# A change to a kernel

A Trainium2 kernel in raw Bass. Each change is traced through the code before it is run; then its result is given, and at the end why.

## The inputs

From the reference program:

~~~python
kernel_name = 'mk_adaln_d1_jaxref_r8_bc00a9'
~~~

The reference program's inputs, by name, type and shape:

~~~text
L0_attn_hidden_states: float32 [8, 512, 128]
L0_attn_Wq: float32 [128, 128]
L0_attn_bq: float32 [128]
L0_attn_Wk: float32 [128, 128]
L0_attn_bk: float32 [128]
L0_attn_Wv: float32 [128, 128]
L0_attn_bv: float32 [128]
L0_attn_Wo: float32 [128, 128]
L0_attn_bo: float32 [128]
L0_attn_rel_emb: float32 [257, 8]
L0_attn_M: float32 [16, 8, 8]
L0_attn_z: float32 [16, 8]
L0_attn_gate_alpha: float32 []
L0_ffn_gate_w: float32 [32, 128]
L0_ffn_gate_bias: float32 [32]
L0_ffn_w_gate: float32 [32, 64, 128]
L0_ffn_w_up: float32 [32, 64, 128]
L0_ffn_w_down: float32 [32, 128, 64]
L0_ffn_sh_gate: float32 [128, 128]
L0_ffn_sh_up: float32 [128, 128]
L0_ffn_sh_down: float32 [128, 128]
L0_c: float32 [8, 128]
L0_wmod: float32 [128, 768]
~~~

## The kernel

This version passes the check below. Parts that the changes do not touch are left out, as marked.

~~~python
from contextlib import ExitStack
import numpy as np
import concourse.bass as bass
from concourse import mybir
F32 = mybir.dt.float32
BF16 = mybir.dt.bfloat16
F32R = mybir.dt.float32r
ALU = mybir.AluOpType
ACT = mybir.ActivationFunctionType
AX_X = mybir.AxisListType.X
P = 128
B, S, D = 8, 512, 128
H, HD = 16, 8
HP = H // 2
KB = S // P
QG = 32
NG = S // QG
MAX_REL = 128
SLOT = 64
PIECES = [(0, 0), (0, 1), (0, 2), (1, 0), (1, 1), (2, 0)]
MROW = HD * len(PIECES)
TW = 2 * S
E, I, G = 32, 64, 8
TOPG, TOPK = 4, 8
BLK = E * I // P
BIG = 3.0e38
SCORE_SCALE = float(1.0 / np.sqrt(np.float32(HD)))
NT = 3
NPAIR = 2
# ... lines 30 to 35 stand in the diff
NGATED = 3
NINNER = 3
# ... lines 38 to 43 stand in the diff
    ctx = ExitStack()
    with ctx:
        def sb(name, shape, dt=F32):
            return ctx.enter_context(nc.sbuf_tensor(name, shape, dt))
        def sem(name):
            return ctx.enter_context(nc.semaphore(name))
        ident = sb("ident", [P, P])
        identb = sb("identb", [P, P], BF16)
        wq, wk, wv, wo = (sb(n, [P, D]) for n in ("wq", "wk", "wv", "wo"))
        bq, bk = sb("bq", [P, 1]), sb("bk", [P, 1])
        bv, bo = sb("bv", [P, D]), sb("bo", [P, 1])
        mod_all = sb("mod_all", [P, 7, B])
        mod_mag = sb("mod_mag", [P, 2, B])
        mz = sb("mz", [P, D + H])
        gate, one_minus_gate = sb("gate", [P, 1]), sb("one_minus_gate", [P, 1])
# ... lines 59 to 74 left out
        x_pre = sb("x_pre", [P, KB, D])
        v_new = x_pre
        mod_pre = sb("mod_pre", [P, 2])
        stats = sb("stats", [P, KB, 6])
        mean_var = sb("mean_var", [P, KB, 2])
        rstd = sb("rstd", [P, KB])
        h_t = sb("h_t", [P, S])
        q_t, k_t = sb("q_t", [P, S]), sb("k_t", [P, S])
        rest = sb("rest", [P, S])
        q_pc, k_pc, far_pc = (sb(n, [P, 3, S], BF16) for n in ("q_pc", "k_pc", "far_pc"))
        q_even, q_odd = sb("q_even", [P, 3, S], BF16), sb("q_odd", [P, 3, S], BF16)
        q_lead = sb("q_lead", [P, HD, S // HD], BF16)
        sigma = sb("sigma", [P, S])
        linear = [sb(n, [P, KB, D]) for n in ("linear_even", "linear_odd")]
        linear_den = sb("linear_den", [P, KB, H])
# ... lines 90 to 97 stand in the diff
        qst = sb("qst", [P, 2, HP, S], BF16)
        qrel = sb("qrel", [P, H, S], BF16)
        probs = sb("probs", [P, 2, H, QU])
        spare = probs[:].rearrange("p a h q -> p (a h q)")
        ctx_t = spare[:, 0:4 * S].rearrange("p (a q) -> p a q", a=4)
        comb_t, attn_t, h2_t = ctx_t[:, 0, :], ctx_t[:, 1, :], ctx_t[:, 3, :]
        h2_nat = spare[:, 2 * S:3 * S].rearrange("p (n d) -> p n d", d=D)
        comb = spare[:, 4 * S:5 * S].rearrange("p (n d) -> p n d", d=D)
        x_res = spare[:, 5 * S:6 * S].rearrange("p (n d) -> p n d", d=D)
        gated = spare[:, 6 * S:9 * S].rearrange("p (a q) -> p a q", a=NGATED)
        silu_g = spare[:, 9 * S:11 * S].rearrange("p (a q) -> p a q", a=2)
        inner = spare[:, 11 * S:14 * S].rearrange("p (a q) -> p a q", a=NINNER)
        y_t = spare[:, 14 * S:15 * S]
        combine_t = sb("combine_t", [3 * E, S], BF16)
        h2_hi, h2_lo = sb("h2_hi", [P, S], F32R), sb("h2_lo", [P, S], F32R)
# ... lines 113 to 143 left out
        ps = ctx.enter_context(nc.psum_tensor("ps", [P, 8, 512], F32))
        bank = [ps[:, n, :] for n in range(8)]
        k_dram = nc.dram_tensor("k_pieces", [2, 3, D, S], BF16, kind="Internal").ap()
        q_dram = nc.dram_tensor("q_pieces", [3, 3, D, S], BF16, kind="Internal").ap()
        max_dram = nc.dram_tensor("max_rows_by_slot", [2, HP, S], BF16, kind="Internal").ap()
# ... lines 149 to 156 left out
        lead_copied, lead_stored, max_stored = sem("lead_copied"), sem("lead_stored"), sem("max_stored")
# ... lines 158 to 167 left out
        content_ready, rel_ready, scores_a, group_maxima, col_max_turned, max_rows_done, max_in = (
            sem(n) for n in ("content_ready", "rel_ready", "scores_a", "group_maxima", "col_max_turned", "max_rows_done", "max_in"))
# ... lines 170 to 177 left out
        logits_done, sigmoid_done, combine_done, combine_turned, combine_t_done = (
            sem(n) for n in ("logits_done", "sigmoid_done", "combine_done", "combine_turned", "combine_t_done"))
# ... lines 180 to 184 left out
        carried = [h_done, x2_done, q_copies_done, stacks_in, content_ready, rel_ready, scores_b, pieces_stored, scores_a,
                   col_max_turned, max_in, exps, pv_done, comb_done, sigma_done, h_turned, far_pieces_done,
                   stored, linear_halves, linear_mm, handed_over, lead_copied, lead_stored,
                   max_stored, inner_done]
# ... lines 189 to 195 left out
        unused = [slice(SLOT * s + MROW, SLOT * (s + 1)) for s in range(2)]
        fills = []
        for s, rows in enumerate(unused):
            own_slot = slice(SLOT * s, SLOT * (s + 1))
            fills += [(qst[own_slot, 1 - s].rearrange("p a q -> p (a q)").bitcast(F32), a["zeros"]),
                      (qst[rows, s].rearrange("p a q -> p (a q)").bitcast(F32), a["zeros"][0:SLOT - MROW])]
            fills += [(qrel[rows, HP * t:HP * (t + 1), :].rearrange("p h q -> p (h q)").bitcast(F32),
                       a["zeros"][0:SLOT - MROW]) for t in range(2)]
            fills += [(dst[rows].rearrange("p a q -> p (a q)").bitcast(F32), a["ones"]) for dst in (kst, kst_far)]
        table_loads = [
            (rel_lead32, a["rel_lead"]), (rel32, a["rel"]), (piece_mask[:], a["piece_mask"]), (wo[:], a["wo"]),
            (w_router[:], a["w_router"]),
            (b_router[:], a["b_router"].partition_broadcast(P)), (sel32[:], a["sel"]),
        ]
        expert_loads = [(wg32, a["wg"]), (wu32, a["wu"]), (wd[:], a["wd"])]
# ... lines 211 to 217 stand in the diff
        ACT_AT = dict(comb=5, attn=8, h2=20, route=23)
        DVE_AT = dict(comb=0, hand=2, residual=11, norm=16, route=26)
        TURN_C = 52
        LEADS = [0] + [2] * 16
# ... lines 222 to 228 stand in the diff
        VALUES = (1, 3, 5, 7)
        POOL_SETS, VEC_SETS = 3, 3
        block = ctx.enter_context(nc.Block())
        @block.sync
        def _(sp):
            def load(pairs, done):
                for dst, src in pairs:
                    sp.dma_start(dst, src).then_inc(done, 16)
            def load_x(b):
                sp.dma_start(x_pre[:], a["x"][bass.ds(b, 1)].rearrange("o (n p) d -> p (o n) d", p=P)
                             ).then_inc(x_in, 16)
            def load_for_output(b):
                sp.wait_ge(pv_done, ONE + NU * (b + 1))
                sp.nop(nofuse=True)
                sp.dma_start(x_res, a["x"][bass.ds(b, 1)].rearrange("o (n p) d -> p (o n) d", p=P)).then_inc(res_in, 16)
            def store_pieces(b, first=False):
                sp.wait_ge(stacks_in, ONE + 16 * N_STACK * b)
                sp.nop(nofuse=True)
# ... lines 247 to 253 left out
                sp.nop(nofuse=True)
                sp.wait_ge(rel_ready, ONE + N_OPS * b)
                sp.dma_start(lead[:].rearrange("p a j -> p (a j)"),
                             lead_dram.rearrange("i (r a) j -> r i (a j)", a=HP)).then_inc(lead_in, 16)
# ... lines 258 to 264 left out
            def load_stacks(b):
                sp.wait_ge(pieces_stored, ONE + 16 * N_STORES * (b + 1))
                sp.nop(nofuse=True)
                sp.wait_ge(scores_b, ONE + KB * NG * b)
                issued = 0
                def issue(dst, src):
                    nonlocal issued
                    sp.dma_start(dst, src).then_inc(stacks_in, 16)
                    issued += 1
                for s in range(2):
                    for r, (pq, _) in enumerate(PIECES):
                        rows = slice(SLOT * s + HD * r, SLOT * s + HD * (r + 1))
                        issue(qst[rows, s], q_dram[0, pq].rearrange("(s d a) q -> s d a q", d=HD, s=2)[s])
                    for r, n, pq, pk in RUNS:
                        rows = slice(SLOT * s + HD * r, SLOT * s + HD * (r + n))
                        for dst, keys in ((kst, k_dram[0]), (kst_far, k_dram[1])):
                            issue(dst[rows].rearrange("p a q -> p (a q)"),
                                  keys[pk:pk + n].rearrange("r (s d a) q -> s r d (a q)", d=HD, s=2)[s])
                        for t in range(2):
                            issue(qrel[rows, HP * t:HP * (t + 1), :].rearrange("p h q -> p (h q)"),
                                  q_dram[1 + s, pq].rearrange("(t d a) q -> t d (a q)", d=HD, t=2)[t].unsqueeze(
# ... lines 286 to 303 stand in the diff
                sp.dma_start(out[bass.ds(b, 1)].rearrange("o (n p) d -> p (o n) d", p=P), x_keep[:]).then_inc(stored, 16)
            load(mod_loads, mod_in)
            load_x(0)
            load(first_loads, first_in)
            load(table_loads, tables_in)
            load(fills, fills_in)
            store_pieces(0, first=True)
# ... lines 311 to 317 stand in the diff
                load_x(b + 1)
# ... lines 319 to 325 stand in the diff
                store_out(t - 1)
            load_for_output(B - 1)
            store_out(B - 2)
            store_out(B - 1)
            sp.wait_ge(stored, ONE + 16 * B)
        @block.gpsimd
        def _(pool):
            for s in carried:
                pool.sem_inc(s, ONE)
            pool.memset(minus_half[:], -0.5).then_inc(pool_set, 1)
            pool.memset(q_even[:], 0.0).then_inc(pool_set, 1)
            pool.memset(q_odd[:], 0.0).then_inc(pool_set, 1)
            def first_norm(b):
                pool.wait_ge(var_done, b + 1)
                pool.tensor_tensor(rstd[:], mean_var[:, :, 1], minus_half[:], ALU.pow).then_inc(rstd_done, 1)
            def query_copies(b):
                pool.wait_ge(q_pieces_done, b + 1)
                pool.nop(nofuse=True)
                pool.wait_ge(pieces_stored, ONE + 16 * N_STORES * b)
                pool.nop(nofuse=True)
                for parity, dst in enumerate((q_even, q_odd)):
                    pool.tensor_copy(dst[:, :, parity:S:2], q_pc[:, :, parity:S:2]).then_inc(q_copies_done, 1)
            def content_operands(b):
                pool.wait_ge(scores_a, ONE + NL * b)
                for part in range(N_OPS):
                    js = slice(part * S // HD // N_OPS, (part + 1) * S // HD // N_OPS)
                    pool.tensor_tensor(content_op[:, js],
                                       q_pc[:, 0, :].rearrange("p (j i) -> p j i", i=HD)[:, js].unsqueeze(2).broadcast_to(
                                           [P, S // HD // N_OPS, HP, HD]),
                                       ownb[:].unsqueeze(1).unsqueeze(3).broadcast_to([P, S // HD // N_OPS, HP, HD]),
                                       ALU.mult).then_inc(content_ready, 1)
            def rel_operands(b):
                pool.wait_ge(lead_in, 16 * (b + 1))
                for part in range(N_OPS):
                    js = slice(part * S // HD // N_OPS, (part + 1) * S // HD // N_OPS)
                    pool.tensor_tensor(rel_op[:, js],
                                       lead[:, :, js].rearrange("p a j -> p j a").unsqueeze(3).broadcast_to(
                                           [P, S // HD // N_OPS, HP, HD]),
                                       ownb[:].unsqueeze(1).unsqueeze(1).broadcast_to([P, S // HD // N_OPS, HP, HD]),
                                       ALU.mult).then_inc(rel_ready, 1)
            def weigh_block(f, n):
                pool.wait_ge(spread_copied, BLK * f + n + 1)
                pool.nop(nofuse=True)
                if n >= NINNER:
                    pool.wait_ge(down_mm, (BLK + 1) * f + n - NINNER + 1)
                    pool.nop(nofuse=True)
# ... lines 372 to 409 left out
        def _(act):
# ... lines 411 to 414 left out
            def turned_h(b):
                act.wait_ge(h_turned, ONE + b + 1)
                act.activation(h_t[:], bank[3], ACT.Identity, bias=mod_pre[:, 0:1],
                               scale=mod_pre[:, 1:2]).then_inc(h_t_done, 1)
            def bias_q(b):
                act.wait_ge(sigma_done, ONE + b)
                act.wait_ge(q_mm, b + 1)
                act.activation(q_t[:], bank[3], ACT.Identity, bias=bq[:]).then_inc(q_biased, 1)
            def bias_k(b):
                act.wait_ge(far_pieces_done, ONE + b)
                act.wait_ge(k_mm, b + 1)
                act.activation(k_t[:], bank[3], ACT.Identity, bias=bk[:]).then_inc(k_biased, 1)
            def copy_lead(b):
                act.wait_ge(q_pieces_done, b + 1)
                act.wait_ge(lead_stored, ONE + 16 * b)
                act.copy(q_lead[:], q_pc[:, 0, :].rearrange("p (j i) -> p i j", i=HD)).then_inc(lead_copied, 1)
            def exp_negative(b):
                act.wait_ge(neg_part_done, b + 1)
                act.activation(sigma[:], sigma[:], ACT.Exp).then_inc(neg_exp_done, 1)
            def copy_combine(b, at):
                act.wait_ge(combine_turned, b + 1)
# ... lines 436 to 442 stand in the diff
                    q0 = QG * (g % UNIT)
                    act.activation(probs[:, u % 2, :, q0:q0 + QG], bank[n % NT].rearrange("p (h q) -> p h q", q=QG),
                                   ACT.Exp, scale=SCORE_SCALE).then_inc(exps, 1)
                    if prepare_next and n == TURN_H:
                        turned_h(b + 1)
                    if prepare_next and n == MM_Q:
                        bias_q(b + 1)
                    if prepare_next and n == MM_K:
                        bias_k(b + 1)
                        copy_lead(b + 1)
                    if prepare_next and n == EXP_NEG:
                        exp_negative(b + 1)
                    if b > 0 and n == TURN_C:
                        copy_combine(b - 1, 3)
            def gate_block(f, n):
# ... lines 458 to 460 left out
                act.activation(silu_g[:, n % 2, :], bank[4], ACT.Silu).then_inc(silu_done, 1)
            def copy_spread(f, n):
# ... lines 463 to 465 left out
                act.copy(spread[:, n % NSPREAD, :], bank[TAIL_BANK]).then_inc(spread_copied, 1)
            def scale_output(f):
                act.wait_ge(kept, 2 * f + 1)
                act.wait_ge(down_mm, (BLK + 1) * (f + 1))
                act.activation(y_t, bank[7], ACT.Identity, scale=mod_y[:, 0:1]).then_inc(y_t_done, 1)
            def after_attend(b, feed, maxima_next):
                act.wait_ge(pv_done, ONE + NU * (b + 1))
                for c in range(2):
                    act.copy(ctx_t[:, c, :], bank[4 + c]).then_inc(ctx_copied_a, 1)
                def steps(h):
                    if h == ACT_AT["comb"]:
                        act.wait_ge(comb_turned, b + 1)
                        act.copy(comb_t, bank[TAIL_BANK]).then_inc(comb_t_done, 1)
                    if h == ACT_AT["attn"]:
                        act.wait_ge(attn_mm, b + 1)
                        act.activation(attn_t, bank[TAIL_BANK], ACT.Identity, bias=mod_post[:, 4:5],
                                       scale=mod_post[:, 0:1]).then_inc(attn_t_done, 1)
                    if h == ACT_AT["h2"]:
                        act.wait_ge(h2_turned, b + 1)
                        act.activation(h2_t, bank[TAIL_BANK], ACT.Identity, bias=mod_post[:, 1:2],
                                       scale=mod_post[:, 2:3]).then_inc(h2_t_done, 1)
                    if h == ACT_AT["route"]:
                        act.wait_ge(logits_done, b + 1)
                        act.activation(score[:], ps[:, TAIL_BANK, 0:KB * E].rearrange("p (n e) -> p n e", e=E),
                                       ACT.Sigmoid).then_inc(sigmoid_done, 1)
# ... lines 491 to 501 left out
                if not maxima_next:
                    copy_combine(b, TAIL_BANK)
# ... lines 504 to 526 left out
        def _(dve):
# ... lines 528 to 537 left out
            def modulation():
                scales, gates = mod_all[:, 1:5:3, :], mod_all[:, 2:6:3, :]
                dve.wait_ge(mod_mm, 1)
                const_link(dve.tensor_copy(mod_all[:, 0:6, :], ps[:, 0, 0:6 * B].rearrange("p (m b) -> p m b", b=B)))
# ... lines 542 to 559 left out
            def variance(link, src, ready):
# ... lines 561 to 563 left out
                dve.nop(nofuse=True)
# ... lines 565 to 575 left out
            def prepare(b, first=False, route_of=None):
# ... lines 577 to 592 left out
                if first:
                    dve.wait_ge(first_in, 16 * len(first_loads))
                    dve.tensor_copy(ownb[:], own[:]).then_inc(masks_ready, 1)
                    dve.tensor_copy(identb[:], ident[:]).then_inc(masks_ready, 1)
# ... lines 597 to 604 left out
                def split(src, pc, done):
                    link(dve.tensor_copy(pc[:, 0, :], src[:]))
                    link(dve.tensor_tensor(rest[:], src[:], pc[:, 0, :], ALU.subtract))
                    link(dve.tensor_copy(pc[:, 1, :], rest[:]))
                    dve.tensor_tensor(pc[:, 2, :], rest[:], pc[:, 1, :], ALU.subtract).then_inc(done, 1)
# ... lines 610 to 618 left out
                dve.wait_ge(scores_a, ONE + NL * b)
                dve.wait_ge(k_biased, b + 1)
                split(k_t, k_pc, k_pieces_done)
                for far in range(2):
                    half = slice(far * S // 2, (far + 1) * S // 2)
                    last = dve.tensor_scalar(k_t[:, half], k_t[:, half], rel_far[:, far:far + 1], None, ALU.add)
# ... lines 625 to 629 left out
                dve.tensor_tensor(v_new[:], bank[3].rearrange("p (n d) -> p n d", d=D),
# ... lines 631 to 633 left out
                for half in range(2):
                    dve.wait_ge(linear_mm, ONE + 2 * b + half + 1)
                    two = ps[:, 3, 0:2 * (D + H)].rearrange("p (n m) -> p n m", m=D + H)
                    den = linear_den[:, 2 * half:2 * half + 2, :]
                    link(dve.tensor_scalar(den, two[:, :, D:D + H], 1e-6, None, ALU.add))
                    link(dve.reciprocal(den, den))
                    link(dve.tensor_scalar(den, den, one_minus_gate[:], None, ALU.mult))
                    dve.tensor_tensor(
                        linear[b % 2][:, 2 * half:2 * half + 2, :].rearrange("p n (h d) -> p n h d", d=HD),
                        two[:, :, 0:D].rearrange("p n (h d) -> p n h d", d=HD),
                        den.unsqueeze(3).broadcast_to([P, 2, H, HD]), ALU.mult).then_inc(linear_halves, 1)
                if count != PREP_LINKS:
                    raise ValueError(f"PREP_LINKS is {count}")
            def hand_over(b):
                dve.wait_ge(v_new_done, b + 1)
                dve.wait_ge(pv_done, ONE + NU * b)
                dve.tensor_copy(v_ones[:, :, :, 0:HD].rearrange("p n h d -> p (n h) d"),
# ... lines 651 to 665 stand in the diff
                dve.wait_ge(silu_done, e + 1)
                dve.wait_ge(up_mm, e + 1)
                if n >= NGATED:
                    dve.wait_ge(inner_done, ONE + BLK * f + n - NGATED + 1)
                dve.tensor_tensor(gated[:, n % NGATED, :], bank[5], silu_g[:, n % 2, :],
                                  ALU.mult).then_inc(gated_done, 1)
            def add_output(f):
                dve.wait_ge(kept, 2 * f + 2)
                dve.wait_ge(y_turned, f + 1)
                dve.tensor_tensor(x_keep[:], bank[OUT_BANK].rearrange("p (n d) -> p n d", d=D), x_keep[:],
                                  ALU.add).then_inc(x2_done, 1)
            def split(b, feed):
                dve.wait_ge(h2_t_done, b + 1)
                if feed:
                    dve.wait_ge(up_mm, (BLK + 1) * b)
# ... lines 681 to 687 left out
            def route(b):
# ... lines 689 to 694 left out
                def rank_groups():
                    dve.wait_ge(sigmoid_done, b + 1)
# ... lines 697 to 707 left out
                    dve.nop(nofuse=True)
# ... lines 709 to 711 left out
                    dve.nop(nofuse=True)
# ... lines 713 to 715 left out
                def choose_experts():
# ... lines 717 to 721 left out
                    dve.nop(nofuse=True)
# ... lines 723 to 725 left out
                    dve.nop(nofuse=True)
# ... lines 727 to 730 left out
                def weigh_experts():
                    link(dve.tensor_tensor(weight[:], score[:], chosen[:], ALU.mult))
                    link(dve.tensor_reduce(weight_sum[:], weight[:], AX_X, ALU.add))
# ... lines 734 to 748 left out
            def after_attend(b, feed, maxima_next):
# ... lines 750 to 755 left out
                def combine_heads():
                    dve.wait_ge(linear_halves, ONE + 2 * (b + 1))
                    dve.wait_ge(ctx_turned, b + 1)
                    local = ps[:, 0:4, :].rearrange("p n (h m) -> p (n h) m", m=32)
# ... lines 760 to 764 left out
                def residual():
                    dve.wait_ge(res_in, 16 * (b + 1))
                    dve.wait_ge(attn_turned, b + 1)
                    dve.tensor_tensor(x1[:], bank[TAIL_BANK].rearrange("p (n d) -> p n d", d=D), x_res,
                                      ALU.add).then_inc(residual_done, 1)
                    dve.wait_ge(residual_done, b + 1)
                def steps(h):
                    if h == DVE_AT["comb"]:
                        combine_heads()
                    if maxima_next and h == DVE_AT["hand"]:
                        hand_over(b + 1)
                    if h == DVE_AT["residual"]:
                        residual()
                        variance(link, x1, var2_done)
                    if h == DVE_AT["norm"]:
                        dve.wait_ge(rstd2_done, b + 1)
                        normalise(x1, h2_nat, h2_done)
                    if not maxima_next and h == DVE_AT["route"]:
                        route(b)
                if feed:
                    dve.wait_ge(kept, 2 * b)
                batch_columns(mod_post, 2, 5, b)
                dve.wait_ge(pv_done, ONE + NU * (b + 1))
                for c in range(2, 4):
                    dve.tensor_copy(ctx_t[:, c, :], bank[4 + c]).then_inc(ctx_copied_v, 1)
# ... lines 790 to 800 stand in the diff
                    steps(3 * k + 2)
                split(b, feed)
                if feed:
                    add_output(b - 1)
                if count != OUT_LINKS:
                    raise ValueError(f"OUT_LINKS is {count}")
            def feed_last(f):
                for n in range(BLK + 1):
                    gate_block(f, n)
                add_output(f)
# ... lines 811 to 818 stand in the diff
                keep(t - 1)
                prepare(t + 1, route_of=t - 1)
                after_attend(t, True, True)
            keep(B - 2)
            route(B - 2)
            after_attend(B - 1, True, False)
            keep(B - 1)
            feed_last(B - 1)
        @block.tensor
        def _(pe):
            pe.wait_ge(silu_c_done, 1)
            for m in range(6):
                last = pe.matmul(ps[:, 0, B * m:B * (m + 1)], wmod[:, D * m:D * (m + 1)], silu_c, start=True, stop=True)
            last.then_inc(mod_mm, 1)
            def turn(dst, src, identity):
                for n in range(KB):
                    last = pe.transpose(dst(n), src(n), identity)
                return last
            def cut(tile, n):
# ... lines 838 to 843 stand in the diff
                pe.matmul(bank[3], w[:], h_t[:], start=True, stop=True).then_inc(done, 1)
            def project_v(b):
                pe.wait_ge(k_biased, b + 1)
                for n in range(KB):
                    last = pe.matmul(cut(bank[3], n), cut(h_t, n), wv[:], start=True, stop=True)
                last.then_inc(v_mm, 1)
            def linear_half(b, half):
                if half == 0:
                    pe.wait_ge(sigma_done, ONE + b + 1)
                    pe.nop(nofuse=True)
                    pe.wait_ge(v_new_done, b + 1)
                else:
                    pe.wait_ge(linear_halves, ONE + 2 * b + 1)
                for n in range(2):
                    last = pe.matmul(ps[:, 3, (D + H) * n:(D + H) * (n + 1)], cut(sigma, 2 * half + n), mz[:],
                                     start=True, stop=True)
                last.then_inc(linear_mm, 1)
            def lead_scores(b, us):
                for u in us:
                    if u % (NL // N_OPS) == 0:
                        part = u // (NL // N_OPS)
                        pe.wait_ge(content_ready, ONE + N_OPS * b + part + 1)
                        pe.nop(nofuse=True)
                        pe.wait_ge(rel_ready, ONE + N_OPS * b + part + 1)
                        pe.nop(nofuse=True)
                    if u == 0:
                        pe.wait_ge(exps, ONE + KB * NG * b)
                        pe.nop(nofuse=True)
                        pe.wait_ge(comb_done, ONE + b)
                        pe.nop(nofuse=True)
                    elif u == 1:
                        pe.wait_ge(linear_halves, ONE + 2 * (b + 1))
                        pe.nop(nofuse=True)
                    else:
                        pe.wait_ge(group_maxima, NL * b + u - NPAIR + 1)
                        pe.nop(nofuse=True)
                    pair = 2 * (u % NPAIR)
                    for s in range(2):
                        rows = slice(SLOT * s, SLOT * (s + 1))
                        pe.matmul(bank[pair + s],
                                  content_op[rows, 2 * u:2 * u + 2].rearrange("p c a i -> p (c a i)"),
                                  k_pc[rows, 0, :], start=True, stop=False, tile_position=(SLOT * s, 0),
                                  skip_group_check=True)
                for u in us:
                    pair = 2 * (u % NPAIR)
                    for c in range(2):
                        j = 2 * u + c
                        t0 = S - 1 - HD * j
                        for s in range(2):
                            rows = slice(SLOT * s, SLOT * (s + 1))
                            last = pe.matmul(ps[SLOT * c:SLOT * (c + 1), pair + s, :],
                                             rel_op[rows, j].rearrange("p a i -> p (a i)"),
# ... lines 896 to 908 stand in the diff
                keys = kst if near(kb, g) else kst_far
                for hp in range(HP):
                    last = pe.matmul(dst.rearrange("p (s a q) -> p a s q", s=2, a=HP)[:, hp], cut(keys[:, hp, :], kb),
                                     qst[:, :, hp, QG * g:QG * (g + 1)], start=(hp == 0),
                                     stop=(hp == HP - 1 and not near(kb, g)), skip_group_check=True)
                by_query = dst.rearrange("p (h q) -> p h q", q=QG)
                for j in range(0, QG if near(kb, g) else 0, 2):
                    q0 = QG * g + j
                    t0 = P * kb - q0 + S - 1
                    last = pe.matmul(by_query[:, :, j:j + 2], rel[:, t0:t0 + P], qrel[:, :, q0:q0 + 2],
# ... lines 919 to 925 stand in the diff
                    if fed is not None:
                        pe.wait_ge(x2_done, ONE + fed)
                        pe.nop(nofuse=True)
                pe.wait_ge(exps, ONE + KB * NG * b + UNIT * (u + 1))
                for c in quarters:
                    for j in range(4):
                        last = pe.matmul(ps[32 * j:32 * (j + 1), 4 + c, QU * half:QU * (half + 1)],
                                         v_ones[:, kb, 4 * c + j, :], probs[:, u % 2, 4 * c + j, :],
                                         start=(u == 0), stop=(kb == KB - 1), tile_position=(0, 32 * j),
                                         skip_group_check=True)
                if 3 in quarters:
                    last.then_inc(pv_done, 1)
            def turn_combine(b, at):
                pe.wait_ge(combine_done, b + 1)
                pe.nop(nofuse=True)
                turn(lambda n: bank[at].bitcast(BF16)[0:3 * E, P * n:P * (n + 1)],
                     lambda n: combine_pc[:, n, :, :].rearrange("p s e -> p (s e)"),
                     identb[:]).then_inc(combine_turned, 1)
# ... lines 944 to 951 stand in the diff
                    if prepare_next and n == TURN_H:
                        turn_h(b + 1)
                    if prepare_next and n == MM_Q:
                        project(b + 1, wq, h_t_done, q_mm)
                    if prepare_next and n == MM_K:
                        project(b + 1, wk, q_biased, k_mm)
                    if prepare_next and n == MM_V:
                        project_v(b + 1)
                    if prepare_next and n == MM_LIN0:
                        linear_half(b + 1, 0)
                    if prepare_next and n == MM_LIN1:
                        linear_half(b + 1, 1)
                    if fed is not None and n == TURN_C:
                        if prepare_next:
                            pe.wait_ge(linear_halves, ONE + 2 * (b + 2))
                            pe.nop(nofuse=True)
# ... lines 968 to 973 left out
            def gate_block(f, n):
# ... lines 975 to 978 left out
                two_part_product(bank[4], wg_hi[:, n, :], wg_lo[:, n, :]).then_inc(gate_mm, 1)
            def up_block(f, n):
                if n >= 1:
                    pe.wait_ge(gated_done, (BLK + 1) * f + n)
                two_part_product(bank[5], wu_hi[:, n, :], wu_lo[:, n, :]).then_inc(up_mm, 1)
            def spread_block(f, n, reader, count):
                pe.wait_ge(reader, count)
                pe.nop(nofuse=True)
                if n >= 1:
                    pe.wait_ge(spread_copied, BLK * f + n)
                    pe.nop(nofuse=True)
                for e in range(2):
                    last = pe.matmul(bank[TAIL_BANK][I * e:I * (e + 1), :],
# ... lines 992 to 994 left out
            def down_block(f, n):
# ... lines 996 to 999 left out
                    pe.wait_ge(gated_done, (BLK + 1) * (f + 1))
                    src = gated[:, n % NGATED, :]
                pe.matmul(bank[7], wd[:, n, :], src, start=(n == 0), stop=(n == BLK)).then_inc(down_mm, 1)
            def turn_output(f):
                pe.wait_ge(y_t_done, f + 1)
                turn(lambda n: cut(bank[OUT_BANK], n), lambda n: cut(y_t, n), ident[:]).then_inc(y_turned, 1)
            def after_attend(b, feed, maxima_next):
                def bank_free(h):
                    spreads = min((h + 1) // 3 - FIRST_BLOCK, BLK)
                    if feed and spreads > 0:
                        pe.nop(nofuse=True)
                        pe.wait_ge(spread_copied, BLK * (b - 1) + spreads)
                        pe.nop(nofuse=True)
                def tail_reader(k):
                    readers = [(PE_AT["comb"], comb_t_done), (PE_AT["attn"], attn_t_done),
# ... lines 1015 to 1020 stand in the diff
                        pe.wait_ge(ctx_copied_a, 2 * b + 2)
                        pe.wait_ge(ctx_copied_v, 2 * b + 2)
                        if maxima_next:
                            pe.nop(nofuse=True)
                            pe.wait_ge(linear_halves, ONE + 2 * (b + 2))
                        if b > 0:
                            pe.nop(nofuse=True)
                            pe.wait_ge(combine_t_done, b)
                        for n in range(KB):
                            for c in range(4):
                                last = pe.transpose(cut(bank[n], c), cut(ctx_t[:, c, :], n), ident[:])
                        last.then_inc(ctx_turned, 1)
                    if h == PE_AT["comb"]:
                        pe.wait_ge(comb_done, ONE + b + 1)
                        bank_free(h)
                        turn(lambda n: cut(bank[TAIL_BANK], n), lambda n: comb[:, n, :], ident[:]).then_inc(comb_turned, 1)
                    if h == PE_AT["attn"]:
                        pe.wait_ge(comb_t_done, b + 1)
                        bank_free(h)
                        pe.matmul(bank[TAIL_BANK], wo[:], comb_t, start=True, stop=True).then_inc(attn_mm, 1)
                    if h == PE_AT["attn_turn"]:
                        pe.wait_ge(attn_t_done, b + 1)
                        bank_free(h)
                        turn(lambda n: cut(bank[TAIL_BANK], n), lambda n: cut(attn_t, n), ident[:]).then_inc(attn_turned, 1)
                    if h == PE_AT["h2"]:
                        pe.wait_ge(h2_done, b + 1)
                        bank_free(h)
                        turn(lambda n: cut(bank[TAIL_BANK], n), lambda n: h2_nat[:, n, :], ident[:]).then_inc(h2_turned, 1)
                    if h == PE_AT["route"]:
                        pe.wait_ge(h2_t_done, b + 1)
                        bank_free(h)
                        for n in range(KB):
                            last = pe.matmul(ps[:, TAIL_BANK, E * n:E * (n + 1)], cut(h2_t, n), w_router[:],
                                             start=True, stop=True)
                        last.then_inc(logits_done, 1)
                for k in range(SLOTS):
                    n = k - FIRST_BLOCK
                    steps(3 * k)
                    leads = range(LEAD_AT[k], LEAD_AT[k + 1]) if maxima_next and k < len(LEADS) else range(0)
                    lead_scores(b + 1, leads)
                    steps(3 * k + 1)
                    if feed and 0 <= n <= BLK:
                        gate_block(b - 1, n)
                        up_block(b - 1, n)
                    if feed and 0 <= n < BLK:
                        spread_block(b - 1, n, *tail_reader(k))
# ... lines 1067 to 1074 stand in the diff
                    bank_free(3 * SLOTS)
                    turn_combine(b, TAIL_BANK)
                if feed:
                    turn_output(b - 1)
                pe.wait_ge(h2_split, b + 1)
            def feed_last(f):
                pe.wait_ge(x2_done, ONE + f)
                pe.nop(nofuse=True)
                for n in range(BLK + 1):
                    gate_block(f, n)
                    up_block(f, n)
                    if n < BLK:
                        spread_block(f, n, combine_t_done, f + 1)
                    if n >= 2:
                        down_block(f, n - 2)
                down_block(f, BLK - 1)
                down_block(f, BLK)
                turn_output(f)
            pe.wait_ge(first_in, 16 * len(first_loads))
            turn_h(0)
            project(0, wq, h_t_done, q_mm)
            project(0, wk, q_biased, k_mm)
            project_v(0)
            linear_half(0, 0)
            linear_half(0, 1)
# ... lines 1100 to 1107 stand in the diff
            pe.wait_ge(experts_in, 16 * len(expert_loads))
            attend(0, True)
            after_attend(0, False, True)
            for t in range(1, B - 1):
                attend(t, True, t - 1)
                after_attend(t, True, True)
            attend(B - 1, False, B - 2)
            after_attend(B - 1, True, False)
            feed_last(B - 1)
def _layouts(v):
    f = np.float32
    t = lambda w: np.ascontiguousarray(np.asarray(w).T)
    by_dim = lambda w: np.asarray(w).reshape(2, HP, HD, -1).transpose(0, 2, 1, 3).reshape(D, -1)
    keys_of = np.clip(np.arange(2)[:, None] - (np.arange(TW) - (S - 1))[None, :], -MAX_REL, MAX_REL) + MAX_REL
    table = np.asarray(v["L0_attn_rel_emb"])[keys_of]
    rel = np.zeros((2, SLOT, TW), f)
    for r in range(len(PIECES)):
        rel[:, HD * r:HD * (r + 1)] = table.transpose(0, 2, 1)
    piece_mask = np.zeros((2, SLOT, 3), f)
# ... lines 1127 to 1130 left out
    rel_far = np.stack([np.tile(np.repeat(np.asarray(v["L0_attn_rel_emb"])[r], HP), 2) for r in (2 * MAX_REL, 0)], 1)
    mz = np.zeros((P, D + H), f)
    for h in range(H):
        rows = slice(SLOT * (h // HP) + h % HP, SLOT * (h // HP + 1), HP)
# ... lines 1135 to 1141 left out
    return {
        "x": np.asarray(v["L0_attn_hidden_states"]), "c": t(v["L0_c"]),
        "rel_lead": np.tile(np.ascontiguousarray(rel_lead.transpose(2, 0, 1)).reshape(SLOT, TW), (2, 1)), "rel_far": rel_far,
# ... lines 1145 to 1155 left out
        "zeros": np.zeros((SLOT, HP * S // 2), f),
        "ones": np.full((SLOT - MROW, HP * S // 2), 0x3F803F80, np.uint32).view(f),
# ... lines 1158 to 1173 left out
~~~

## The check

Each version is built for the chip and then run in the instruction-level simulator with its race detector on. The run must end, and the outputs must be finite and agree with the reference within bounds. A version can fail by a data race, a semaphore race, a deadlock, NaN or inf, wrong values, a read of memory that it has not written, or a refusal by the build. The simulator fills memory that was never written with NaN and refuses most reads of bytes that still belong to an earlier tile.

## Change 1, to the kernel above

~~~diff
--- before.py
+++ after.py
@@ -30,6 +30,7 @@
 QL = 16
 NL = S // QL
 TAIL_BANK, OUT_BANK = 6, 4
+MAX_BANK = (TAIL_BANK, 3)
 UNIT = 8
 NU = KB * NG // UNIT
 QU = QG * UNIT
@@ -38,6 +39,9 @@
 NSPREAD = 2
 ONE = 1
 PREP_LINKS, OUT_LINKS, ROUTE_LINKS = 18, 5, 21
+def tile_of(n):
+    half, rest = divmod(n, KB * NG // 2)
+    return rest // UNIT, half * UNIT + rest % UNIT
 def near(kb, g):
     return abs(kb - g * QG // P) <= 1
 def build(nc, a, out):
@@ -90,8 +94,8 @@
         lead = sb("lead", [P, HP, S // HD], BF16)
         content_op = sb("content_op", [P, S // HD, HP, HD], BF16)
         rel_op = sb("rel_op", [P, S // HD, HP, HD], BF16)
-        col_max = sb("col_max", [P, 2, NL], BF16)
-        max_rows = sb("max_rows", [2 * NL, P], BF16)
+        col_max = sb("col_max", [P, 2, 2, NL // 2], BF16)
+        max_rows = sb("max_rows", [NL, 2, P], BF16)
         v_ones = sb("v_ones", [P, KB, H, 32])
         kst = sb("kst", [P, HP, S], BF16)
         kst_far = sb("kst_far", [P, HP, S], BF16)
@@ -211,7 +215,6 @@
         N_STORES = 5
         RUNS = [(0, 3, 0, 0), (3, 2, 1, 0), (5, 1, 2, 0)]
         N_STACK = 2 * (len(PIECES) + 4 * len(RUNS))
-        N_MAX = 2
         N_OPS = 4
         TURN_H, MM_Q, MM_K, MM_V, EXP_NEG, MM_LIN0, MM_LIN1 = 18, 21, 26, 34, 37, 42, 48
         PE_AT = dict(context=0, comb=5, attn=8, attn_turn=11, h2=20, route=23)
@@ -222,7 +225,7 @@
         LEAD_AT = [sum(LEADS[:k]) for k in range(len(LEADS) + 1)]
         if LEAD_AT[-1] != NL:
             raise ValueError(f"NL is {LEAD_AT[-1]}")
-        TURN_AT = len(LEADS)
+        TURN_AT = (9, len(LEADS))
         FIRST_BLOCK = 0
         SECOND_NORM = 5
         SLOTS = FIRST_BLOCK + BLK + 2
@@ -286,18 +289,20 @@
                                       0).broadcast_to([n, HD, HP * S]))
                 if issued != N_STACK:
                     raise ValueError(f"N_STACK is {issued}")
-            def load_maxima(b):
-                sp.wait_ge(max_in, ONE + 32 * b)
+            def load_maxima(b, half):
+                columns = slice(half * S // 2, (half + 1) * S // 2)
+                sp.wait_ge(max_in, ONE + 32 * (2 * b + half))
                 sp.nop(nofuse=True)
-                sp.wait_ge(max_rows_done, b + 1)
+                sp.wait_ge(max_rows_done, 2 * b + half + 1)
                 for s in range(2):
-                    sp.dma_start(max_dram[s].rearrange("a (u x) -> u a x", x=QL),
-                                 max_rows[NL * s:NL * (s + 1), :].rearrange("u (a x) -> u a x", a=HP)
+                    sp.dma_start(max_dram[s, :, columns].rearrange("a (u x) -> u a x", x=QL),
+                                 max_rows[NL // 2 * s:NL // 2 * (s + 1), half, :].rearrange("u (a x) -> u a x", a=HP)
                                  ).then_inc(max_stored, 16)
-                sp.wait_ge(max_stored, ONE + 32 * (b + 1))
+                sp.wait_ge(max_stored, ONE + 32 * (2 * b + half + 1))
                 sp.nop(nofuse=True)
                 for s in range(2):
-                    sp.dma_start(qst[SLOT * s + MROW:SLOT * s + MROW + 1, s], max_dram[s:s + 1]).then_inc(max_in, 16)
+                    sp.dma_start(qst[SLOT * s + MROW:SLOT * s + MROW + 1, s, :, columns],
+                                 max_dram[s:s + 1, :, columns]).then_inc(max_in, 16)
             def store_out(b):
                 sp.wait_ge(x2_done, ONE + b + 1)
                 sp.nop(nofuse=True)
@@ -311,7 +316,8 @@
             sp.wait_ge(fills_in, 16 * len(fills))
             sp.nop(nofuse=True)
             load_stacks(0)
-            load_maxima(0)
+            load_maxima(0, 0)
+            load_maxima(0, 1)
             def one_batch(b):
                 sp.wait_ge(handed_over, ONE + b + 1)
                 sp.nop(nofuse=True)
@@ -319,7 +325,8 @@
                 store_pieces(b + 1)
                 load_for_output(b)
                 load_stacks(b + 1)
-                load_maxima(b + 1)
+                load_maxima(b + 1, 0)
+                load_maxima(b + 1, 1)
             one_batch(0)
             for t in range(1, B - 1):
                 one_batch(t)
@@ -436,7 +443,7 @@
                 act.copy(combine_t[:], bank[at].bitcast(BF16)[0:3 * E, 0:S]).then_inc(combine_t_done, 1)
             def attend(b, prepare_next):
                 for n in range(KB * NG):
-                    kb, g, u = n // NG, n % NG, n // UNIT
+                    (kb, g), u = tile_of(n), n // UNIT
                     if n % UNIT == 0:
                         act.wait_ge(pv_done, ONE + NU * b + max(u - 1, 0))
                     act.wait_ge(scores_b, ONE + KB * NG * b + n + 1)
@@ -651,15 +658,17 @@
                                 v_new[:].rearrange("p n (h d) -> p (n h) d", d=HD)).then_inc(handed_over, 1)
             def lead_maxima(b, u):
                 if u == 0:
-                    dve.wait_ge(col_max_turned, ONE + b)
+                    dve.wait_ge(col_max_turned, ONE + 2 * b)
                 dve.wait_ge(scores_a, ONE + NL * b + u + 1)
                 pair = 2 * (u % NPAIR)
-                dve.tensor_reduce(col_max[:, :, u], ps[:, pair:pair + 2, :], AX_X, ALU.max).then_inc(group_maxima, 1)
-            def negate_maxima(b):
-                dve.wait_ge(max_stored, ONE + 32 * b)
-                dve.wait_ge(col_max_turned, ONE + b + 1)
-                dve.tensor_scalar(max_rows[:].rearrange("r (a c i) -> r c a i", a=HP, c=2),
-                                  bank[0].bitcast(BF16)[0:2 * NL, 0:P].rearrange("r (c a i) -> r c a i", a=HP, c=2),
+                dve.tensor_reduce(col_max[:, u // (NL // 2), :, u % (NL // 2)], ps[:, pair:pair + 2, :], AX_X, ALU.max).then_inc(group_maxima, 1)
+            def negate_maxima(b, half):
+                if b > 0:
+                    dve.wait_ge(max_stored, ONE + 32 * (2 * b + half - 1))
+                dve.wait_ge(col_max_turned, ONE + 2 * b + half + 1)
+                dve.tensor_scalar(max_rows[:, half, :].rearrange("r (a c i) -> r c a i", a=HP, c=2),
+                                  bank[MAX_BANK[half]].bitcast(BF16)[0:NL, 0:P].rearrange(
+                                      "r (c a i) -> r c a i", a=HP, c=2),
                                   -1.0, None, ALU.mult).then_inc(max_rows_done, 1)
             def gate_block(f, n):
                 e = (BLK + 1) * f + n
@@ -790,11 +799,13 @@
                 for k in range(SLOTS):
                     n = k - FIRST_BLOCK
                     steps(3 * k)
+                    if maxima_next and k == TURN_AT[0] + 1:
+                        negate_maxima(b + 1, 0)
                     if maxima_next and k < len(LEADS):
                         for u in range(LEAD_AT[k], LEAD_AT[k + 1]):
                             lead_maxima(b + 1, u)
-                    if maxima_next and k == TURN_AT:
-                        negate_maxima(b + 1)
+                    if maxima_next and k == TURN_AT[1]:
+                        negate_maxima(b + 1, 1)
                     steps(3 * k + 1)
                     if feed and 0 <= n <= BLK:
                         gate_block(b - 1, n)
@@ -811,8 +822,10 @@
             prepare(0, first=True)
             hand_over(0)
             for u in range(NL):
+                if u == NL // 2 + 1:
+                    negate_maxima(0, 0)
                 lead_maxima(0, u)
-            negate_maxima(0)
+            negate_maxima(0, 1)
             prepare(1)
             after_attend(0, False, True)
             for t in range(1, B - 1):
@@ -838,6 +851,8 @@
                 return tile[:, P * n:P * (n + 1)]
             def turn_h(b):
                 pe.wait_ge(h_done, ONE + b + 1)
+                pe.nop(nofuse=True)
+                pe.wait_ge(max_rows_done, 2 * b)
                 turn(lambda n: cut(bank[3], n), lambda n: x_pre[:, n, :], ident[:]).then_inc(h_turned, 1)
             def project(b, w, before, done):
                 pe.wait_ge(before, b + 1)
@@ -896,13 +911,13 @@
                                              rel_lead[rows, t0:t0 + S], start=False, stop=True,
                                              tile_position=(SLOT * s, SLOT * c), skip_group_check=True)
                     last.then_inc(scores_a, 1)
-            def turn_col_max(b):
-                pe.wait_ge(group_maxima, NL * (b + 1))
+            def turn_col_max(b, half):
+                pe.wait_ge(group_maxima, NL * b + NL // 2 * (half + 1))
                 pe.nop(nofuse=True)
-                pe.transpose(bank[0].bitcast(BF16)[0:2 * NL, 0:P], col_max[:].rearrange("p s u -> p (s u)"),
-                             identb[:]).then_inc(col_max_turned, 1)
+                pe.transpose(bank[MAX_BANK[half]].bitcast(BF16)[0:NL, 0:P],
+                             col_max[:, half].rearrange("p s u -> p (s u)"), identb[:]).then_inc(col_max_turned, 1)
             def full_scores(b, n):
-                kb, g = n // NG, n % NG
+                kb, g = tile_of(n)
                 dst = bank[n % NT]
                 if n >= NT:
                     pe.wait_ge(exps, ONE + KB * NG * b + n - NT + 1)
@@ -919,7 +934,7 @@
                                      start=False, stop=(j == QG - 2), skip_group_check=True)
                 last.then_inc(scores_b, 1)
             def values(b, u, quarters, fed):
-                kb, half = u // 2, u % 2
+                half, kb = u // KB, u % KB
                 if u == 0 and 0 in quarters:
                     pe.wait_ge(handed_over, ONE + b + 1)
                     pe.nop(nofuse=True)
@@ -944,8 +959,11 @@
             def attend(b, prepare_next, fed=None):
                 pe.wait_ge(stacks_in, ONE + 16 * N_STACK * (b + 1))
                 pe.nop(nofuse=True)
-                pe.wait_ge(max_in, ONE + 16 * N_MAX * (b + 1))
+                pe.wait_ge(max_in, ONE + 32 * (2 * b + 1))
                 for n in range(KB * NG):
+                    if n == KB * NG // 2:
+                        pe.wait_ge(max_in, ONE + 32 * (2 * b + 2))
+                        pe.nop(nofuse=True)
                     full_scores(b, n)
                     if n >= UNIT and n % UNIT in VALUES:
                         values(b, n // UNIT - 1, [VALUES.index(n % UNIT)], fed)
@@ -1015,6 +1033,8 @@
                                (PE_AT["attn_turn"], residual_done), (PE_AT["h2"], h2_t_done),
                                (PE_AT["route"], sigmoid_done)]
                     passed = [done for at, done in readers if at <= 3 * k + 1]
+                    if maxima_next and k > TURN_AT[0]:
+                        return max_rows_done, 2 * b + 3
                     return (passed[-1], b + 1) if passed else (combine_t_done, b)
                 def steps(h):
                     if h == PE_AT["context"]:
@@ -1067,8 +1087,12 @@
                     if feed and 2 <= n < BLK + 2:
                         down_block(b - 1, n - 2)
                     steps(3 * k + 2)
-                    if maxima_next and k == TURN_AT:
-                        turn_col_max(b + 1)
+                    if maxima_next and k == TURN_AT[0]:
+                        pe.wait_ge(sigmoid_done, b + 1)
+                        bank_free(3 * k + 2)
+                        turn_col_max(b + 1, 0)
+                    if maxima_next and k == TURN_AT[1]:
+                        turn_col_max(b + 1, 1)
                 if feed:
                     down_block(b - 1, BLK)
                 if not maxima_next:
@@ -1100,8 +1124,10 @@
             pe.wait_ge(masks_ready, 2)
             pe.wait_ge(rel_lead_ready, 1)
             for u in range(NL):
+                if u == NL // 2 + 1:
+                    turn_col_max(0, 0)
                 lead_scores(0, [u])
-            turn_col_max(0)
+            turn_col_max(0, 1)
             pe.wait_ge(consts_ready, 4)
             pe.wait_ge(vec_set, VEC_SETS)
             pe.wait_ge(tables_in, 16 * len(table_loads))
~~~

### Trace

1. Hunks in order.
- MAX_BANK = (6, 3): banks for the turned maxima.
- `tile_of(n)`: new tile order.
- col_max becomes [P,2,2,16], max_rows [32,2,128].
- N_MAX is removed and TURN_AT becomes (9, 17).
- `load_maxima(b, half)`: max_in, max_stored, max_rows_done, max_dram, and the qst maximum row by column half. It is called twice per batch.
- ACT `attend` uses tile_of.
- `lead_maxima`/`negate_maxima`: new indices and counts.
- DVE slots: negate half 0 at k=10, half 1 at k=17; batch 0 at u=17 and at the end.
- PE `turn_h` gains a wait on max_rows_done.
- `turn_col_max(b, half)` uses banks 6 and 3.
- `full_scores`, `values`: new order. `attend`: max_in waits at the start and at n=32.
- `tail_reader` returns max_rows_done for k>9. PE turns follow k=9 and k=17, and batch 0 follows suit.

2. Tile order. KB*NG is 64. n=0 gives (0,0), n=8 gives (1,0), n=31 gives (3,7), n=32 gives (0,8), n=63 gives (3,15). `values` has `half, kb = u // KB, u % KB`: u=3 is half 0, kb 3; u=4 is half 1, kb 0. ACT writes q0 = 32*(g%8) in slot u%2, and g%8 equals n%8. PE and ACT agree, and pv_done still counts 8 per batch.

3. Does the accumulation survive? `start=(u == 0)` clears the bits of each bank 4..7 × quadrant over the whole 2 KiB, as the Trainium skill's PSUM page states. Half 1 now first writes at u=4 with start false. Bits of columns 256..511 are still clear if no other matmul touched banks 4..7 meanwhile. Between them in `attend` run full_scores (banks 0..2) and turn_h, project, project_v, linear_half (bank 3). The u=4 write therefore overwrites and u=5..7 add.

4. Shapes. `col_max[:, u // 16, :, u % 16]` is [P,2], matching the reduction of [P,2,512]. `col_max[:, half]` flattens to 32 columns, row s*16+u after the turn. The negation reads [32,128] as (c a i) = 2*8*8 and writes it as (a c i). The store takes rows 16s..16s+15, [16,8,16], into 256 columns split as u=16, x=16. The row load is [1,8,256] on both sides. Partition starts of 16 occur only in DMAs; the engine accesses start at 0. The transpose output is 128 even bf16 elements at unit step, so pairs are aligned words.

5. Store counts. (b,half) finishes max_stored at 1+32(2b+half+1). Rewriting max_rows half of batch b needs (b-1,half), i.e. 1+32(2b+half-1), exactly the DVE wait. b=1, half 0: 33; half 1: 65. SP reuses max_dram only after max_in reaches 1+32(2b+half), and each pair is awaited before the next is issued, so no threshold mixes increments of two pairs. Every DMA completion is counted in full.

6. Can PE read qst's maximum row early? Start of attend(b): max_in ≥ 1+32(2b+1), which is half 0's two DMAs. n=0..31 read queries 32g for g in 0..7, at most column 255. Half 1's DMA writes columns 256..511 of the same row meanwhile, disjoint bytes. n=32 waits for 1+32(2b+2). Next batch's writes follow `load_stacks(b+1)`, which waits scores_b at 1+64(b+1). Closed.

7. col_max. Batch b's u=0 waits col_max_turned ≥ 1+2b, both earlier turns. PE turns half 0 after group_maxima ≥ 32b+16 while DVE writes index 1, disjoint bytes.

8. Bank 6 in after_attend. At k=9 the latest fixed reader is the sigmoid (PE step 23, k=7); PE waits sigmoid_done ≥ b+1. bank_free(29) waits spread_copied ≥ 16(b-1)+10, and spread n=9 was issued in that slot. Earlier steps such as h=5 already wait for the same slot's spread, so this form of wait does not depend on a later slot. The next spread, k=10, waits max_rows_done ≥ 2b+3; negate_maxima(b+1,0) raises it to 2(b+1)+1 = 2b+3. Without feed there are no spreads. Values of the next batch write bank 6 after max_in, which follows the negation.

9. Is there a cycle around k=9,10? LEAD_AT[9]=16, so DVE's k=8 ends with maximum u=15 and group_maxima reaches 16 of the batch. PE's turn needs no later DVE work. DVE at k=10 negates after PE's k=9 turn. PE k=10 leads u=18,19 need 17 and 18 maxima, done in DVE's k=9. PE's spread then needs the negation, which precedes DVE's k=10 leads and gate. Batch 0: PE turns after issuing u=16; DVE negates after reducing u=16. No cycle. ACT lines 491 to 501 are left out, but the new PE waits at k=9 use only counts of slots up to that one.

10. Bank 3. In batch 0 attend may now begin before negate half 1 finishes. Full scores touch banks 0..2 only. First writer of bank 3 is turn_h(b+1) at n=18, with `pe.wait_ge(max_rows_done, 2 * b)`; for turn_h(b+1) that is 2b+2, both halves of b. On the last batch there is no turn_h; turn_combine(B-2, 3) at n=52 comes after the n=32 wait on max_in, which implies the negation. A collision there is excluded.

11. Did bank 0's old protection matter? Banks 0..2 were last read by the maxima, all awaited before turn half 1. Batch 0 likewise.

12. turn_h(0) waits for max_rows_done ≥ 0. Other printed waits keep to at least 1, often through ONE. A zero threshold is met at once, and no increment needs to arrive. It is a possible builder objection, though no printed line supports one. negate guards the case b=0, where half 0 would give -31.

13. Wait placement. PE at k=9 without feed: wait sigmoid_done, wait group_maxima, nop. Two adjacent waits also occur at ctx_copied_a/ctx_copied_v. load_maxima, turn_h and n=32 separate their waits with nops.

14. SP progress. load_maxima(b+1,0) needs DVE's k=10, and load_for_output(b) was issued before it. store_out follows half 1; DVE's half 1 negation at k=17 precedes add_output. No ring.

15. Weighing: every count matches its producer. The riskiest new access is the half 1 negation reading bank 3, closed by the max_rows_done wait in turn_h and, on the last batch, by the n=32 max_in wait. The forecast is a pass, with small doubt over the zero wait and the unseen ACT slots.

Verdict before the run: it passes the check (chance of passing: 83 in 100).

### Result

The version passed the check. It also gave the right result on a Trainium2 chip.

## Why change 1 passed

A near version failed with a data race:

~~~text
PsumBankConflict: PSUM bank conflict (core 0): PE WRITE(ps) and the earlier Activation READ(ps) both use PSUM bank 6, partitions 0-31, and nothing orders them: the earlier instruction is Activation instruction #84 and engine PE is only synchronized with Activation instructions through #83.
Prior Instruction I-1851 : ACT Activation wait:S[logits_done]>=1 out=[dt.float32@score_set:[[128, 128], [1, 128]]] in=[dt.float32@ps_set+3072:[[4096, 128], [1, 128]], 0, 1, 0] func=ActivationFunctionType.Sigmoid  update:S[sigmoid_done]++1
[cut]
~~~

From that version to this one:

~~~diff
--- before.py
+++ after.py
@@ -1089,4 +1089,5 @@
                     steps(3 * k + 2)
                     if maxima_next and k == TURN_AT[0]:
+                        pe.wait_ge(sigmoid_done, b + 1)
                         bank_free(3 * k + 2)
                         turn_col_max(b + 1, 0)
~~~

The most exposed place is the new half 0 turn into bank 6. At `k == TURN_AT[0]`, which is 9, `turn_col_max(b + 1, 0)` makes PE write partitions 0-31 of bank 6. ACT's last fixed use of that bank is the Sigmoid at `ACT_AT["route"]` = 23, slot 7, which increments `sigmoid_done`. The line that orders the two is `pe.wait_ge(sigmoid_done, b + 1)`.

The near version lacks only that line. Its message names PE's write and ACT's Sigmoid read, with the wait `S[logits_done]>=1`, so b = 0. In that call `feed` is False: `bank_free(29)` waits for nothing and no spread runs. With feed, the spread of slot 9 already takes `sigmoid_done` from `tail_reader(9)`. The remaining wait, on `group_maxima`, shows that DVE reduced its leads; the printed DVE slots up to 8 wait for no `sigmoid_done` when `maxima_next` is set.

The rule is that two engines on one bank × 32-partition quadrant must be ordered. The message and the Trainium skill's PSUM page both give it. Afterwards, spreads wait for `max_rows_done` ≥ 2b+3, the count that the half 0 negation produces. Half 1 uses bank 3, and `turn_h` waits for both negations of the batch before.

The trace in hindsight. The forecast was right. Step 8 decided it: it places the sigmoid in slot 7, quotes PE's wait for `sigmoid_done` ≥ b+1, computes 10 spreads for `bank_free(29)`, and matches 2b+3 to the negation. It did not say that without feed this wait is the only protection. Step 15 ranked bank 3 as riskiest, while the near version's run failed at bank 6. Step 9 rested in part on left-out ACT lines 491 to 501, and step 10's `turn_combine` call at n = 52 is inferred from `copy_combine(b - 1, 3)`, since the PE call is not printed. The result settles step 12's doubt for this build: the wait for 0 in `turn_h(0)` is accepted, and the correct chip run shows no hang from it.

To carry over. When a new PE write reuses a PSUM bank, find the last reader on each other engine and check the wait on it in every call variant, above all the one where optional work, whose waits would otherwise cover it, is switched off.
